# Attention slot schedule, row-maximum load order, weight-split subtraction and expert-ring reload pacing

A Trainium2 kernel in raw Bass, reviewed for correctness before it was run.

## The reference

~~~python
import numpy as np
import jax
import jax.numpy as jnp
def _softmax(x, axis=-1):
    return jax.nn.softmax(x, axis=axis)
def _gelu(x):
    return jax.nn.gelu(x, approximate=True)
def _silu(x):
    return jax.nn.silu(x)
def _sigmoid(x):
    return jax.nn.sigmoid(x)
def _layernorm(x, axis=-1, eps=1e-05):
    m = jnp.mean(x, axis=axis, keepdims=True)
    v = jnp.var(x, axis=axis, keepdims=True)
    return (x - m) / jnp.sqrt(v + eps)
def _scatter_add(tgt, idx, src, axis=0):
    return tgt.at[idx].add(src)
def _segment_sum(src, seg, n):
    return jax.ops.segment_sum(src, seg, n)
kernel_name = 'mk_adj_ffn_d2_adj_r2_f5fae4'
def setup_inputs(seed: int=0):
    np.random.seed(seed)
    _w = jnp.asarray
    def _rec_inputs():
        import jax
        import jax.numpy as jnp
        _gk = jax.random.key(seed)
        x = -0.0002928 + 1 * jax.random.normal(jax.random.fold_in(_gk, 1), (1354, 256), jnp.float32)
        _w = (1.0 + jnp.arange(1354, dtype=jnp.float32)) ** (-0.5)
        _w = _w / _w.mean()
        _pij = jnp.clip(0.0014771 * _w[:, None] * _w[None, :], 0.0, 1.0)
        _a = jax.random.uniform(jax.random.fold_in(_gk, 2), (1354, 1354)) < _pij
        _a = jnp.logical_or(_a, jnp.eye(1354, dtype=bool))
        _af = _a.astype(jnp.float32)
        _af = _af * jax.random.uniform(jax.random.fold_in(_gk, 3), (1354, 1354), jnp.float32, 0.05, 1)
        adj = _af
        return (x, adj)
    x, adj = _rec_inputs()
    def _L0_gnn_setup():
        import jax, jax.numpy as jnp
        import numpy as np
        N = 4096
        D = 256
        key = jax.random.key(seed)
        k1, k2 = jax.random.split(key)
        inp = jax.random.normal(k1, (N, D), dtype=jnp.float32)
        A = jax.random.uniform(k2, (N, N), dtype=jnp.float32)
        W = jnp.ones((D,), dtype=jnp.float32)
        return {'input': inp, 'A': A, 'W': W}
    _L0_gnn_all = _L0_gnn_setup()
    _L0_gnn_in = {k: v for k, v in _L0_gnn_all.items() if k in ('W',)}
    del _L0_gnn_all
    def _L0_ffn_setup():
        import jax, jax.numpy as jnp
        import numpy as np
        D_MODEL = 256
        D_FF = 1024
        N_HEADS = 8
        N_EXPERTS = 8
        TOP_K = 2
        CAPACITY_FACTOR = 1.6
        BATCH = 2048
        SEQ = 16
        LN_EPS = 1e-05
        def _layernorm(x, g, b):
            mu = x.mean(-1, keepdims=True)
            var = ((x - mu) ** 2).mean(-1, keepdims=True)
            return (x - mu) * jax.lax.rsqrt(var + LN_EPS) * g + b
        def _moe(xf, router_w, router_b, w1, b1, w2, b2):
            T = xf.shape[0]
            probs = jax.nn.softmax(xf @ router_w + router_b, axis=-1)
            _, topk_idx = jax.lax.top_k(probs, TOP_K)
            capacity = int(np.ceil(T * CAPACITY_FACTOR / N_EXPERTS))
            out = jnp.zeros_like(xf)
            tok = jnp.arange(T)
            for i in range(N_EXPERTS):
                mask = (topk_idx == i).any(-1)
                pos = jnp.where(mask, tok, T)
                sel = jnp.sort(pos)[:capacity]
                xi = xf[jnp.minimum(sel, T - 1)]
                hi = jax.nn.gelu(xi @ w1[i] + b1[i], approximate=False)
                yi = hi @ w2[i] + b2[i]
                out = out.at[sel].set(yi, mode='drop')
            return out
        key = jax.random.key(seed)
        ks = jax.random.split(key, 24)
        s = 0.02
        d, f, e = (D_MODEL, D_FF, N_EXPERTS)
        inp = {'x': jax.random.normal(ks[0], (BATCH, SEQ, d), dtype=jnp.float32), 'ln1_g': jnp.ones((d,), jnp.float32), 'ln1_b': jnp.zeros((d,), jnp.float32), 'ln2_g': jnp.ones((d,), jnp.float32), 'ln2_b': jnp.zeros((d,), jnp.float32), 'wq': jax.random.normal(ks[1], (d, d)) * s, 'bq': jnp.zeros((d,)), 'wk': jax.random.normal(ks[2], (d, d)) * s, 'bk': jnp.zeros((d,)), 'wv': jax.random.normal(ks[3], (d, d)) * s, 'bv': jnp.zeros((d,)), 'wo': jax.random.normal(ks[4], (d, d)) * s, 'bo': jnp.zeros((d,)), 'router_w': jax.random.normal(ks[5], (d, e)) * s, 'router_b': jnp.zeros((e,)), 'w1': jax.random.normal(ks[6], (e, d, f)) * s, 'b1': jnp.zeros((e, f)), 'w2': jax.random.normal(ks[7], (e, f, d)) * s, 'b2': jnp.zeros((e, d))}
        return inp
    _L0_ffn_all = _L0_ffn_setup()
    _L0_ffn_in = {k: v for k, v in _L0_ffn_all.items() if k in ('ln1_g', 'ln1_b', 'ln2_g', 'ln2_b', 'wq', 'bq', 'wk', 'bk', 'wv', 'bv', 'wo', 'bo', 'router_w', 'router_b', 'w1', 'b1', 'w2', 'b2')}
    del _L0_ffn_all
    def _L1_gnn_setup():
        import jax, jax.numpy as jnp
        import numpy as np
        N, IN_DIM, OUT_DIM = (4096, 256, 256)
        ALPHA = 0.2
        EPS = 1e-09
        key = jax.random.key(seed)
        k1, k2, k3, k4, k5 = jax.random.split(key, 5)
        feat = jax.random.normal(k1, (N, IN_DIM), dtype=jnp.float32)
        counting_attn = jax.random.uniform(k2, (N, N), dtype=jnp.float32)
        W = jax.random.normal(k3, (IN_DIM, OUT_DIM), dtype=jnp.float32) / np.sqrt(IN_DIM)
        attn_l = jax.random.normal(k4, (OUT_DIM, 1), dtype=jnp.float32) * 0.1
        attn_r = jax.random.normal(k5, (OUT_DIM, 1), dtype=jnp.float32) * 0.1
        return {'feat': feat, 'counting_attn': counting_attn, 'W': W, 'attn_l': attn_l, 'attn_r': attn_r}
    _L1_gnn_all = _L1_gnn_setup()
    _L1_gnn_in = {k: v for k, v in _L1_gnn_all.items() if k in ('W', 'attn_l', 'attn_r')}
    del _L1_gnn_all
    def _L1_ffn_setup():
        import jax, jax.numpy as jnp
        import numpy as np
        NUM_EXPERTS = 8
        TOP_K = 2
        HIDDEN = 256
        INTERMEDIATE = 1024
        BATCH, SEQ = (8, 1024)
        key = jax.random.key(seed)
        ks = jax.random.split(key, 7)
        s_in = 1.0 / np.sqrt(HIDDEN)
        s_mid = 1.0 / np.sqrt(INTERMEDIATE)
        return {'x': jax.random.normal(ks[0], (BATCH, SEQ, HIDDEN), jnp.float32), 'Wg': jax.random.normal(ks[1], (HIDDEN, NUM_EXPERTS), jnp.float32) * s_in, 'bg': jnp.zeros((NUM_EXPERTS,), jnp.float32), 'W1': jax.random.normal(ks[2], (NUM_EXPERTS, HIDDEN, INTERMEDIATE), jnp.float32) * s_in, 'b1': jnp.zeros((NUM_EXPERTS, INTERMEDIATE), jnp.float32), 'W2': jax.random.normal(ks[3], (NUM_EXPERTS, INTERMEDIATE, HIDDEN), jnp.float32) * s_mid, 'b2': jnp.zeros((NUM_EXPERTS, HIDDEN), jnp.float32)}
    _L1_ffn_all = _L1_ffn_setup()
    _L1_ffn_in = {k: v for k, v in _L1_ffn_all.items() if k in ('Wg', 'bg', 'W1', 'b1', 'W2', 'b2')}
    del _L1_ffn_all
    return {'x': x, 'adj': adj, 'L0_gnn_W': _L0_gnn_in['W'], 'L0_ffn_ln1_g': _L0_ffn_in['ln1_g'], 'L0_ffn_ln1_b': _L0_ffn_in['ln1_b'], 'L0_ffn_ln2_g': _L0_ffn_in['ln2_g'], 'L0_ffn_ln2_b': _L0_ffn_in['ln2_b'], 'L0_ffn_wq': _L0_ffn_in['wq'], 'L0_ffn_bq': _L0_ffn_in['bq'], 'L0_ffn_wk': _L0_ffn_in['wk'], 'L0_ffn_bk': _L0_ffn_in['bk'], 'L0_ffn_wv': _L0_ffn_in['wv'], 'L0_ffn_bv': _L0_ffn_in['bv'], 'L0_ffn_wo': _L0_ffn_in['wo'], 'L0_ffn_bo': _L0_ffn_in['bo'], 'L0_ffn_router_w': _L0_ffn_in['router_w'], 'L0_ffn_router_b': _L0_ffn_in['router_b'], 'L0_ffn_w1': _L0_ffn_in['w1'], 'L0_ffn_b1': _L0_ffn_in['b1'], 'L0_ffn_w2': _L0_ffn_in['w2'], 'L0_ffn_b2': _L0_ffn_in['b2'], 'L1_gnn_W': _L1_gnn_in['W'], 'L1_gnn_attn_l': _L1_gnn_in['attn_l'], 'L1_gnn_attn_r': _L1_gnn_in['attn_r'], 'L1_ffn_Wg': _L1_ffn_in['Wg'], 'L1_ffn_bg': _L1_ffn_in['bg'], 'L1_ffn_W1': _L1_ffn_in['W1'], 'L1_ffn_b1': _L1_ffn_in['b1'], 'L1_ffn_W2': _L1_ffn_in['W2'], 'L1_ffn_b2': _L1_ffn_in['b2']}
def reference(x, adj, L0_gnn_W, L0_ffn_ln1_g, L0_ffn_ln1_b, L0_ffn_ln2_g, L0_ffn_ln2_b, L0_ffn_wq, L0_ffn_bq, L0_ffn_wk, L0_ffn_bk, L0_ffn_wv, L0_ffn_bv, L0_ffn_wo, L0_ffn_bo, L0_ffn_router_w, L0_ffn_router_b, L0_ffn_w1, L0_ffn_b1, L0_ffn_w2, L0_ffn_b2, L1_gnn_W, L1_gnn_attn_l, L1_gnn_attn_r, L1_ffn_Wg, L1_ffn_bg, L1_ffn_W1, L1_ffn_b1, L1_ffn_W2, L1_ffn_b2):
    import jax
    import jax.numpy as jnp
    def _L0_gnn_ref(input, A, W):
        import jax, jax.numpy as jnp
        import numpy as np
        N = 4096
        D = 256
        hidden = input * W
        return A @ hidden
    def _L0_ffn_ref(x, ln1_g, ln1_b, ln2_g, ln2_b, wq, bq, wk, bk, wv, bv, wo, bo, router_w, router_b, w1, b1, w2, b2):
        import jax, jax.numpy as jnp
        import numpy as np
        D_MODEL = 256
        D_FF = 1024
        N_HEADS = 8
        N_EXPERTS = 8
        TOP_K = 2
        CAPACITY_FACTOR = 1.6
        BATCH = 2048
        SEQ = 16
        LN_EPS = 1e-05
        def _layernorm(x, g, b):
            mu = x.mean(-1, keepdims=True)
            var = ((x - mu) ** 2).mean(-1, keepdims=True)
            return (x - mu) * jax.lax.rsqrt(var + LN_EPS) * g + b
        def _moe(xf, router_w, router_b, w1, b1, w2, b2):
            T = xf.shape[0]
            probs = jax.nn.softmax(xf @ router_w + router_b, axis=-1)
            _, topk_idx = jax.lax.top_k(probs, TOP_K)
            capacity = int(np.ceil(T * CAPACITY_FACTOR / N_EXPERTS))
            out = jnp.zeros_like(xf)
            tok = jnp.arange(T)
            for i in range(N_EXPERTS):
                mask = (topk_idx == i).any(-1)
                pos = jnp.where(mask, tok, T)
                sel = jnp.sort(pos)[:capacity]
                xi = xf[jnp.minimum(sel, T - 1)]
                hi = jax.nn.gelu(xi @ w1[i] + b1[i], approximate=False)
                yi = hi @ w2[i] + b2[i]
                out = out.at[sel].set(yi, mode='drop')
            return out
        B, S, D = x.shape
        dk = D // N_HEADS
        h = _layernorm(x, ln1_g, ln1_b)
        q = (h @ wq + bq).reshape(B, S, N_HEADS, dk)
        k = (h @ wk + bk).reshape(B, S, N_HEADS, dk)
        v = (h @ wv + bv).reshape(B, S, N_HEADS, dk)
        scores = jnp.einsum('bqhd,bkhd->bhqk', q, k) / np.sqrt(dk).astype(np.float32)
        attn = jax.nn.softmax(scores, axis=-1)
        ctx = jnp.einsum('bhqk,bkhd->bqhd', attn, v).reshape(B, S, D)
        x = x + ctx @ wo + bo
        h2 = _layernorm(x, ln2_g, ln2_b)
        moe_out = _moe(h2.reshape(-1, D), router_w, router_b, w1, b1, w2, b2)
        return x + moe_out.reshape(B, S, D)
    def _L1_gnn_ref(feat, counting_attn, W, attn_l, attn_r):
        import jax, jax.numpy as jnp
        import numpy as np
        N, IN_DIM, OUT_DIM = (4096, 256, 256)
        ALPHA = 0.2
        EPS = 1e-09
        h = feat @ W
        a1 = h @ attn_l
        a2 = h @ attn_r
        a = jax.nn.leaky_relu(a1 + a2.T, ALPHA)
        a = a - jnp.max(a, axis=1, keepdims=True)
        nomi = jnp.exp(a) * counting_attn
        deno = jnp.sum(nomi, axis=1, keepdims=True)
        a_nor = nomi / (deno + EPS)
        ret = jax.nn.elu(a_nor @ h)
        return ret
    def _L1_ffn_ref(x, Wg, bg, W1, b1, W2, b2):
        import jax, jax.numpy as jnp
        import numpy as np
        NUM_EXPERTS = 8
        TOP_K = 2
        HIDDEN = 256
        INTERMEDIATE = 1024
        BATCH, SEQ = (8, 1024)
        B, S, H = x.shape
        xf = x.reshape(B * S, H)
        logits = xf @ Wg + bg
        probs = jax.nn.softmax(logits, axis=-1)
        _, top_idx = jax.lax.top_k(probs, TOP_K)
        mask = jnp.any(top_idx[:, :, None] == jnp.arange(NUM_EXPERTS)[None, None, :], axis=1)
        comb = probs * mask.astype(probs.dtype)
        out = jnp.zeros_like(xf)
        for e in range(NUM_EXPERTS):
            h = jax.nn.gelu(xf @ W1[e] + b1[e])
            y = h @ W2[e] + b2[e]
            out = out + comb[:, e:e + 1] * y
        return out.reshape(B, S, H)
    x = x + _L0_gnn_ref(_layernorm(x, axis=-1), adj, L0_gnn_W)
    x = x + _L0_ffn_ref(_layernorm(x, axis=-1)[None], L0_ffn_ln1_g, L0_ffn_ln1_b, L0_ffn_ln2_g, L0_ffn_ln2_b, L0_ffn_wq, L0_ffn_bq, L0_ffn_wk, L0_ffn_bk, L0_ffn_wv, L0_ffn_bv, L0_ffn_wo, L0_ffn_bo, L0_ffn_router_w, L0_ffn_router_b, L0_ffn_w1, L0_ffn_b1, L0_ffn_w2, L0_ffn_b2)[0]
    x = x + _L1_gnn_ref(_layernorm(x, axis=-1), adj, L1_gnn_W, L1_gnn_attn_l, L1_gnn_attn_r)
    x = x + _L1_ffn_ref(_layernorm(x, axis=-1)[None], L1_ffn_Wg, L1_ffn_bg, L1_ffn_W1, L1_ffn_b1, L1_ffn_W2, L1_ffn_b2)[0]
    return x
_drawn_inputs = setup_inputs
def setup_inputs(seed=0):
    import zlib
    import numpy as np
    out = dict(_drawn_inputs(seed))
    spreads = {'L0_gnn_W': (1.0, 0.2),
     'L0_ffn_ln1_g': (1.0, 0.6),
     'L0_ffn_ln1_b': (0.0, 0.77),
     'L0_ffn_ln2_g': (1.0, 0.2),
     'L0_ffn_ln2_b': (0.0, 0.287),
     'L0_ffn_bq': (0.0, 0.8),
     'L0_ffn_bk': (0.0, 2.0),
     'L0_ffn_bv': (0.0, 0.436),
     'L0_ffn_bo': (0.0, 0.283),
     'L0_ffn_router_b': (0.0, 0.1),
     'L0_ffn_b1': (0.0, 0.584),
     'L0_ffn_b2': (0.0, 0.366),
     'L1_ffn_bg': (0.0, 0.363),
     'L1_ffn_b1': (0.0, 0.748),
     'L1_ffn_b2': (0.0, 0.509)}
    factors = {'L0_ffn_wq': 8.0,
     'L0_ffn_wk': 8.0,
     'L0_ffn_wv': 7.384,
     'L0_ffn_wo': 2.88,
     'L1_gnn_attn_l': 3.589}
    for name, (base, spread) in spreads.items():
        noise = np.random.default_rng([zlib.crc32(name.encode()), seed]).standard_normal(out[name].shape)
        drawn = base * np.exp(spread * noise) if base else spread * noise
        out[name] = jnp.asarray(drawn.astype(out[name].dtype))
    for name, factor in factors.items():
        out[name] = (out[name] * factor).astype(out[name].dtype)
    return out
~~~

## The kernel before

This version passed the check below.

Parts that the change does not touch are left out, as marked.

~~~python
from contextlib import ExitStack
import numpy as np
import concourse.bass as bass
from concourse import mybir
F32 = mybir.dt.float32
F32R = mybir.dt.float32r
BF16 = mybir.dt.bfloat16
I32 = mybir.dt.int32
ALU = mybir.AluOpType
ACT = mybir.ActivationFunctionType
AX_X = mybir.AxisListType.X
P = 128
N = 1354
D = 256
DT = D // P
T = -(-N // P)
NP = T * P
LAST = N - (T - 1) * P
H = 8
DK = D // H
QC = 452
QB = 4
THIRDS = 3
COVER = THIRDS * QC
PARTS = (4, 4, 3)
NC4 = NP // QB
KB = 3
KC = 452
E = 8
F = 1024
FT = F // P
CAP = int(np.ceil(N * 1.6 / E))
CAPP = CAP + CAP % 2
CT = -(-CAPP // P)
CREM = CAPP - (CT - 1) * P
# ... lines 36 to 38 left out
ROW = D + 1 + E
AWAY = 4096.0
WCOLS = DT * F + FT * D + FT + DT
# ... lines 42 to 44 left out
RING = 4
SPLIT = 1024
PIECES = 8
SLOTCOLS = 2 * B1AT
LO1 = DT * F
AT2 = 2 * DT * F
FAR = 1.0e6
UNDER = -87.3365
EPS = 1e-5
SCALE = float(1.0 / np.sqrt(np.float32(DK)))
GA = 8
GB = T - GA
X_PARTS = ((0, 4), (4, 8), (8, T))
C_ID = 0
C_TRI = C_ID + P
C_VALID = C_TRI + P
C_LT = C_VALID + T
C_OFF = C_LT + E * E
C_LE = C_OFF + E
C_K = C_LE + E * E
C_TILE = C_K + T
C_TOK = C_TILE + TILES1 + 1
C_SPARE = C_TOK + T
C_END = C_SPARE + 1
V_G1, V_B1, V_G2, V_B2, V_BQ, V_BK = (2 * i for i in range(6))
V_RB, V_GB = 12, 13
V_END = 14
# ... lines 72 to 87 left out
def build_program(nc, a, out):
    with ExitStack() as ctx:
# ... lines 90 to 93 left out
        def place(name, shape, dtype=F32, parts=P):
            offsets[name] = cursor[0]
            size = int(np.prod(shape)) * (2 if dtype == BF16 else 4)
            t = nc.alloc_sbuf_tensor_at(name, [parts] + list(shape), dtype, offset=cursor[0])
            cursor[0] += -(-size // 32) * 32
# ... lines 99 to 153 left out
        arena = cursor[0]
        assert arena + RING * SLOTCOLS * 4 <= top, (arena, top)
        w_ring = place("w_ring", [RING, SLOTCOLS], F32R)
        half_l1 = arena + RING // 2 * SLOTCOLS * 4
        cursor[0] = arena
        adj0 = [place(f"adj0_{i}", [NP]) for i in range(3)]
# ... lines 160 to 182 left out
        m_rows = place("m_rows", [P], F32R, 2 * T)
        part_hi = place("part_hi", [SPLIT], F32R)
        cursor[0] = offsets["lgt"]
        part = [place(f"part{i}", [SPLIT]) for i in range(2)]
        cursor[0] = offsets["lgt"]
        part_lo = [place(f"part_lo{i}", [SPLIT], F32R) for i in range(2)]
        assert cursor[0] <= offsets["mask"]
        cursor[0] = offsets["expo0"]
# ... lines 191 to 257 left out
        ps = ctx.enter_context(nc.psum_tensor("ps", [P, 8, 512], F32))
# ... lines 259 to 262 left out
        def scratch(name, shape):
            return nc.dram_tensor(name, shape, F32, kind="Internal").ap()
# ... lines 265 to 268 left out
        def sem(name):
            return ctx.enter_context(nc.semaphore(name))
# ... lines 271 to 347 left out
        WAL_DONE, MAX_TURNED, MAX_SPREAD, COMB_TURNED = 1, 2, 3, 4
# ... lines 349 to 366 left out
        s_w1 = sem("w_ring_half_loaded")
        s_ring = sem("w_ring_reloaded")
        s_part = [sem(f"weight_part_loaded{i}") for i in range(2)]
        s_part_split = sem("weight_part_split_step")
        s_hi_out = sem("weight_part_high_written")
        s_lo_out = [sem(f"weight_part_low_written{i}") for i in range(2)]
# ... lines 373 to 388 left out
        s_goal = sem("row_goals_ready")
        s_sum0 = sem("sums_begun")
        s_sum = sem("tile_added_to_sums")
        s_combt = sem("comb_t_ready")
        s_b2 = sem("b2_products_done")
        s_x2 = sem("layer0_tile_summed")
        s_out = sem("output_written")
        s_b2_add = sem("b2_added")
        qk_chunks = [(hi_d, lo_d, mt, c) for mt in range(DT) for hi_d, lo_d in ((q_hi_d, q_lo_d), (k_hi_d, k_lo_d))
                     for c in range(QB)]
        HALF = len(qk_chunks) // 2
        def qk_bank(n):
            return n if n < HALF else 3 + (n - HALF) % 5
        def qk_pieces(n):
            hi_d, lo_d, mt, c = qk_chunks[n]
            if hi_d is q_hi_d or c < QB - 1:
                return ((0, NC4, qk_bank(n)),)
            return ((0, N - c * NC4, qk_bank(n)), (N - c * NC4, NC4, qk_bank(n - c)))
        def qk_bias(n):
            hi_d, lo_d, mt, c = qk_chunks[n]
            v = (V_BQ if hi_d is q_hi_d else V_BK) + mt
            return vecs[:, v:v + 1]
        w_l0_b2 = [b[:, FT:FT + DT] for b in b_l0]
        W1 = slice(0, DT * F)
        W2 = slice(DT * F, B1AT)
        hg_flat = u_or_h[:, 0:T * D]
        UNITS = THIRDS * T
        CHUNKS = T * KB
        WTS = 16 * 8
        PARTS1 = E * B1AT // SPLIT
        PRIMED = 1
        primed = [s_exp, s_av, s_cr, *s_cout, s_h0, s_hlo, s_y0_ps, s_yt, s_yo_ps, s_yo, *s_ys,
                  s_g1, s_y1_ps, s_y1, s_ring]
        block = ctx.enter_context(nc.Block())
        GROUPS = [range(third * T + sum(PARTS[:n]), third * T + sum(PARTS[:n + 1]))
                  for third in range(H * THIRDS) for n in range(len(PARTS))]
        TURN = [(h + 1) * CHUNKS + h + min(2, (H - 1 - h) * CHUNKS) for h in range(H)]
        SLOTS = H * CHUNKS + H
        def chunk_of(slot):
            return divmod(slot - sum(at < slot for at in TURN), CHUNKS)
        FILL = TURN[0] + 7
        BESIDE = 4
        AHEAD = 8
        def slots_by(phase):
            return min(SLOTS, FILL + -(-SLOTS * (phase + 1) // len(GROUPS)) + min(phase + 1, AHEAD))
        YT_AT = 3
        @block.sync
        def _(sp):
            for n, (lo, hi) in enumerate(X_PARTS):
                sp.dma_start(x_res[:, lo:hi, :], a["x"][lo * P:hi * P, :].rearrange("(t p) d -> p t d", p=P)).then_inc(s_x[n], 16)
            sp.dma_start(const[:, :], a["const"]).then_inc(s_const, 16)
            sp.dma_start(rows[:, :, :].rearrange("p a d -> p (a d)"),
                         a["rows"].partition_broadcast(P)).then_inc(s_const, 16)
            adj = a["adj_t"].rearrange("(t p) n -> t p n", p=P)
            for j in range(3):
                sp.dma_start(adj0[j][:, :], adj[j]).then_inc(s_adj0[j], 16)
            for name, dst in (("vecs", vecs[:, :]), ("w_attn", w_attn[:, :, :, :]), ("w_graph", w_graph[:, :, 0:D]),
                              ("w_graph_t", w_graph_t[:, :, :]), ("attn_lr", attn_lr[:, :, :]),
                              ("w_router", w_router[:, :, :, :]), ("b2_l1", b2_l1[:, :])):
                sp.dma_start(dst, a[name]).then_inc(s_wts, 16)
            sp.dma_start(b1_l1[:, :, :], a["w_l1"][:, :, B1AT:W1COLS]).then_inc(s_wts, 16)
            def load_row(slots, loaded, readers, j, k):
                sp.wait_ge(readers, j - 2)
                sp.dma_start(slots[k][:, :], adj[j]).then_inc(loaded[k], 16)
            for j in range(3, T):
                load_row(adj0, s_adj0, s_alo, j, j % 3)
            sp.wait_ge(s_zero, 1)
            sp.dma_start(xs0_d.rearrange("(k p) d -> p k d", p=P),
                         zeros[:, None, 0:D].to_broadcast([P, SLOTS0 // P, D])).then_inc(s_zfill, 16)
            sp.dma_start(xs1_d.rearrange("(k p) d -> p k d", p=P),
                         zeros[:, None, :].to_broadcast([P, TILES1, ROW])).then_inc(s_zfill, 16)
            sp.dma_start(sum_d[NP:NP + P, :], zeros[:, 0:D]).then_inc(s_zfill, 16)
            sp.wait_ge(s_g0_row, T)
            for e in range(2):
                sp.dma_start(w_l0[e][:, :], a["w_l0"][e]).then_inc(s_w0[e], 16)
            def store_qk(n):
                hi_d, lo_d, mt, c = qk_chunks[n]
                there = (slice(mt * P, mt * P + P), slice(c * NC4, c * NC4 + NC4))
                sp.wait_ge(s_qk_hi, n + 1)
                sp.dma_start(hi_d[there], proj_hi[n % 3].bitcast(F32)[:, :]).then_inc(s_qk_out[n % 3], 16)
# ... lines 469 to 476 left out
            def load_stack(h):
                k, rows_at = h % 3, slice(h * DK, (h + 1) * DK)
                for b, src in enumerate((q_hi_d, q_hi_d, q_lo_d)):
                    sp.dma_start(q_st[k].bitcast(F32)[b * DK:(b + 1) * DK, :], src[rows_at, :]).then_inc(s_stack[k], 16)
                for b, src in enumerate((k_hi_d, k_lo_d, k_hi_d)):
                    sp.dma_start(k_st[k].bitcast(F32)[b * DK:(b + 1) * DK, :], src[rows_at, :]).then_inc(s_stack[k], 16)
            def load_values(k, h):
                sp.dma_start(v_st[k][:, :, 0:DK], v_all[:, :, h * DK:(h + 1) * DK]).then_inc(s_v_st[k], 16)
            def load_max(h):
                sp.wait_ge(s_mx, TURN[h] + 1)
                sp.dma_start(q_st[h % 3].bitcast(F32)[3 * DK:3 * DK + 2, :].rearrange("c (t p) -> c t p", p=P),
                             m_rows.bitcast(F32)[:, :]).then_inc(s_mload[h % 3], 16)
            load_stack(0)
            load_stack(1)
            sp.wait_ge(s_v, T)
            load_values(0, 0)
            load_values(1, 1)
            for n in range(HALF, 2 * HALF):
                store_qk(n)
            load_max(0)
            load_stack(2)
            def store_third(h, third):
                rows_at = slice((h % 4) * DK, (h % 4 + 1) * DK)
                cols = slice(third * QC, (third + 1) * QC)
                n = h * THIRDS + third
                if n == 0:
                    sp.wait_ge(s_pad, 1)
                sp.wait_ge(s_cr, PRIMED + n + 1)
                for b, dst in enumerate((ctx_even, den_even, ctx_odd, den_odd)):
                    sp.dma_start(dst[rows_at, h // 4, cols],
                                 ctx_raw[n % 2][b * DK:(b + 1) * DK, :]).then_inc(s_cout[n % 2], 16)
            for h in range(H):
                if h >= 1:
                    if h + 2 < H:
                        if h + 2 == H // 2:
                            stored(2 * HALF)
                        sp.wait_ge(s_s2, h * UNITS)
                        load_stack(h + 2)
                    store_third(h - 1, 2)
                    if h + 1 < H:
                        load_values((h + 1) % 2, h + 1)
                store_third(h, 0)
                store_third(h, 1)
                if h + 1 < H:
                    load_max(h + 1)
            store_third(H - 1, 2)
            def load_xs0(k, e):
                sp.dma_start(xs0[k][:, 0:CT - 1, :], xs0_d[bass.ds(e * CAPP, (CT - 1) * P), :]
                             .rearrange("(c p) d -> p c d", p=P)).then_inc(s_xs0[k], 16)
                sp.dma_start(xs0[k][0:CREM, CT - 1, :],
                             xs0_d[bass.ds(e * CAPP + (CT - 1) * P, CREM), :]).then_inc(s_xs0[k], 16)
            sp.wait_ge(s_scat, 16 * T)
            load_xs0(0, 0)
            load_xs0(1, 1)
            def experts(i, last):
                for k in range(2):
                    e = i * 2 + k
                    if not last:
                        sp.wait_ge(s_w1lo, e + 1)
                        sp.wait_ge(s_w2lo, e + 1)
                        sp.dma_start(w_l0[k][:, :], a["w_l0"][bass.ds(e + 2, 1), :, :]
                                     .rearrange("a p n -> p (a n)")).then_inc(s_w0[k], 16)
                        sp.wait_ge(s_xt_ps, e + 1)
                        load_xs0(k, e + 2)
                    sp.wait_ge(s_yo, PRIMED + e + 1)
                    sp.dma_start(ys0_d[bass.ds(e * CAPP, (CT - 1) * P), :].rearrange("(c p) d -> p c d", p=P),
                                 y0[k][:, 0:CT - 1, :]).then_inc(s_ys[k], 16)
                    sp.dma_start(ys0_d[bass.ds(e * CAPP + (CT - 1) * P, CREM), :],
                                 y0[k][0:CREM, CT - 1, :]).then_inc(s_ys[k], 16)
            with sp.Fori(0, E // 2 - 1) as i:
                experts(i, False)
            experts(E // 2 - 1, True)
            sp.wait_ge(s_y0_ps, PRIMED + E)
            for j in range(3):
                sp.dma_start(adj1[j][:, :], adj[j]).then_inc(s_adj1[j], 16)
            for t in range(T):
                sp.wait_ge(s_gath[t], 16)
            sp.wait_ge(s_hi_out, 16 * PARTS1)
            for k in range(2):
                sp.wait_ge(s_lo_out[k], 16 * (PARTS1 // 2))
            sp.dma_start(w_ring.bitcast(F32)[:, RING // 2:RING, :], w_split_d[:, RING // 2:RING, :]).then_inc(s_w1, 16)
            with sp.Fori(0, (T - 3) // 3) as i:
                for k in range(3):
                    load_row(adj1, s_adj1, s_w, i * 3 + (3 + k), k)
            for j in range(3 + (T - 3) // 3 * 3, T):
                load_row(adj1, s_adj1, s_w, j, j % 3)
            sp.wait_ge(s_z, T)
            sp.dma_start(w_ring.bitcast(F32)[:, 0:RING // 2, :], w_split_d[:, 0:RING // 2, :]).then_inc(s_w1, 16)
            sp.wait_ge(s_b2_add, T)
            sp.dma_start(sum_d[0:NP, :].rearrange("(t p) d -> p t d", p=P), x_res[:, :, :]).then_inc(s_sum0, 16)
            sp.wait_ge(s_te, 1)
            sp.wait_ge(s_w1, 32)
            for e in range(RING, E):
                due = sp.value_load(ends_due[0:1, e - RING:e - RING + 1], min_val=PRIMED + 1, max_val=PRIMED + TILES1)
                sp.wait_ge(s_y1_ps, due)
                for c in range(PIECES):
                    cols = slice(c * SLOTCOLS // PIECES, (c + 1) * SLOTCOLS // PIECES)
                    sp.dma_start(w_ring.bitcast(F32)[:, e - RING, cols], w_split_d[:, e, cols]).then_inc(s_ring, 16)
                    sp.wait_ge(s_ring, PRIMED + 16 * ((e - RING) * PIECES + c + 1))
            sp.wait_ge(s_sum, 16 * TILES1)
            even = N // 64 * 64
            sp.dma_start(out[0:even, :].rearrange("(a b) d -> a (b d)", a=64),
                         sum_d[0:even, :].rearrange("(a b) d -> a (b d)", a=64)).then_inc(s_out, 16)
            sp.dma_start(out[even:N, :], sum_d[even:N, :]).then_inc(s_out, 16)
            sp.wait_ge(s_out, 2 * 16)
        @block.gpsimd
        def _(pool):
            for s in primed:
                pool.sem_inc(s, PRIMED)
            pool.memset(zeros[:, :], 0.0).then_inc(s_zero, 1)
            pool.memset(ones[:, :], 1.0).then_inc(s_ones, 1)
            pool.memset(v_all[:, T - 1, :], 0.0).then_inc(s_vz, 1)
            for k in range(2):
                pool.memset(v_st[k][:, 0:T - 1, DK:2 * DK], 1.0).then_inc(s_vz, 1)
                pool.memset(v_st[k][:, T - 1, DK:2 * DK], 0.0).then_inc(s_vz, 1)
            pool.wait_ge(s_vz, 5)
            for k in range(2):
                pool.memset(v_st[k][0:LAST, T - 1, DK:2 * DK], 1.0).then_inc(s_vz, 1)
            for k in range(3):
                pool.memset(k_st[k].bitcast(F32)[3 * DK:3 * DK + 2, :], 1.0).then_inc(s_kone, 1)
            pool.wait_ge(s_vz, 7)
            pool.wait_ge(s_kone, 3)
            for n in range(HALF, 2 * HALF):
                pool.wait_ge(s_qk_hi, n + 1)
                pool.tensor_tensor(proj_lo[n % 3][:, :], proj[n % 3][:, :], proj_hi[n % 3].bitcast(F32)[:, :],
                                   ALU.subtract).then_inc(s_qk_lo, 1)
            pool.memset(ctx_even[:, :, COVER:NP], 0.0).then_inc(s_pad, 1)
            def load_part(n):
                e, c = divmod(n, B1AT // SPLIT)
                if n >= 2:
                    pool.wait_ge(s_lo_out[n % 2], 16 * (n // 2))
                pool.dma_start(part[n % 2][:, :], a["w_l1"][:, e, c * SPLIT:(c + 1) * SPLIT]).then_inc(s_part[n % 2], 16)
            def split_rows(n, low):
                e, c = divmod(n, B1AT // SPLIT)
                if c < DT * F // SPLIT:
                    return w_split_d[:, e, LO1 * low + c * SPLIT:LO1 * low + (c + 1) * SPLIT]
                at = AT2 + 2 * (c * SPLIT - DT * F)
                return w_split_d[:, e, at:at + 2 * SPLIT].rearrange("p (f b n) -> p f b n", b=2, n=D)[:, :, low, :]
            def shaped(n, tile):
                c = n % (B1AT // SPLIT)
                return tile[:, :] if c < DT * F // SPLIT else tile[:, :].rearrange("p (f n) -> p f n", n=D)
            load_part(0)
            for n in range(PARTS1):
                k = n % 2
                pool.wait_ge(s_part[k], 16 * (n // 2 + 1))
                if n:
                    pool.wait_ge(s_hi_out, 16 * n)
                pool.tensor_copy(part_hi[:, :], part[k][:, :]).then_inc(s_part_split, 1)
                pool.wait_ge(s_part_split, 2 * n + 1)
                pool.dma_start(split_rows(n, 0), shaped(n, part_hi.bitcast(F32))).then_inc(s_hi_out, 16)
                if n + 1 < PARTS1:
                    load_part(n + 1)
                pool.tensor_tensor(part_lo[k][:, :], part[k][:, :], part_hi.bitcast(F32)[:, :],
                                   ALU.subtract).then_inc(s_part_split, 1)
                pool.wait_ge(s_part_split, 2 * n + 2)
                pool.dma_start(split_rows(n, 1), shaped(n, part_lo[k].bitcast(F32))).then_inc(s_lo_out[k], 16)
            pool.wait_ge(s_hi_out, 16 * PARTS1)
            pool.wait_ge(s_zfill, 48)
            pool.wait_ge(s_norm_dve, normed_dve(3))
            pool.wait_ge(s_norm_act, normed_act(3))
            pool.wait_ge(s_idx, 1)
            for t in range(T):
                pool.indirect_dma_start(
                    out=xs0_d[:, :], out_offset=bass.IndirectOffsetOnAxis(ap=idx[:, 0, t:t + 1], axis=0),
                    in_=nat[:, t, :], in_offset=None, bounds_check=SLOTS0 - 1, oob_is_err=False).then_inc(s_scat, 16)
            pool.wait_ge(s_u2, T)
            pool.tensor_tensor(x_res[:, :, :], x_res[:, :, :], u[:, :, :], ALU.add).then_inc(s_x1u, 1)
            pool.wait_ge(s_scat, 16 * T)
            pool.memset(nat[:, :, :], 0.0).then_inc(s_gz, 1)
            pool.wait_ge(s_gz, 1)
            for k in range(2):
                pool.wait_ge(s_ys[k], PRIMED + 32 * (E // 2))
            for t in range(T):
                pool.indirect_dma_start(
                    out=nat[:, t, :], out_offset=None, in_=ys0_d[:, :],
                    in_offset=bass.IndirectOffsetOnAxis(ap=idx[:, 0, t:t + 1], axis=0),
                    bounds_check=SLOTS0 - 1, oob_is_err=False).then_inc(s_gath[t], 16)
            pool.wait_ge(s_norm_dve, normed_dve(5))
            pool.wait_ge(s_norm_act, normed_act(5))
            for n in range(2):
                pool.wait_ge(s_idx, 2 + n)
                for t in range(T):
                    pool.indirect_dma_start(
                        out=xs1_d[:, :], out_offset=bass.IndirectOffsetOnAxis(ap=idx[:, n, t:t + 1], axis=0),
                        in_=sent[:, t, :], in_offset=None, bounds_check=SLOTS1 - 1,
                        oob_is_err=False).then_inc(s_scat1, 16)
            def load_rows1(t):
                if t >= 3:
                    pool.wait_ge(s_x1_ps, t - 2)
                    pool.wait_ge(s_goal, t - 2)
# ... lines 667 to 682 left out
        def _(act):
# ... lines 684 to 686 left out
            def turned(r, g, b):
                for n in range(3):
                    lo, hi = 4 * n * P, min(4 * n + 4, T) * P
                    act.wait_ge(s_tr, 6 * r + 2 * n + 1)
                    if g is None:
                        act.activation(nt[:, 0, lo:hi], ps[:, 2 * n, 0:hi - lo], ACT.Identity).then_inc(s_tr_act, 1)
                    else:
                        act.activation(nt[:, 0, lo:hi], ps[:, 2 * n, 0:hi - lo], ACT.Identity,
                                       bias=vecs[:, b:b + 1], scale=vecs[:, g:g + 1]).then_inc(s_tr_act, 1)
# ... lines 696 to 712 left out
            def qk_high(n):
# ... lines 714 to 716 left out
                for lo, hi, bank in qk_pieces(n):
                    if n >= HALF:
                        act.activation(proj[n % 3][:, lo:hi], ps[:, bank, 0:hi - lo], ACT.Identity, bias=qk_bias(n))
                    last = act.activation(proj_hi[n % 3][:, lo:hi], ps[:, bank, 0:hi - lo], ACT.Identity, bias=qk_bias(n))
                last.then_inc(s_qk_hi, 1)
            for n in range(HALF):
                qk_high(n)
# ... lines 724 to 764 left out
            def expert0(i, k, first=False, more=True):
                e = i * 2 + k
                act.wait_ge(s_w1lo, e + 1)
                for f in range(FT):
# ... lines 769 to 772 left out
                    if f == YT_AT and not first:
                        rows_out(e - 1, 1 - k, i * 32 if k else i * 32 - 32)
                if more:
                    act.wait_ge(s_y0_ps, PRIMED + e)
                    weights_high(1 - k, i * 16 + (16 if k == 0 else 32))
                act.wait_ge(s_y0_ps, PRIMED + e + 1)
                act.wait_ge(s_yo_ps, PRIMED + e)
                for c in range(DT):
                    last = act.activation(y0_t[:, c, :], ps[:, 4 + c, 0:CAPP], ACT.Identity, bias=w_l0_b2[k][:, c:c + 1])
                last.then_inc(s_yt, 1)
            expert0(0, 0, first=True)
            expert0(0, 1)
# ... lines 785 to 800 left out
            for n in range(3):
                lo, hi = 4 * n * P, min(4 * n + 4, T) * P
                for c in range(2):
                    act.wait_ge(s_clip, 2 * n + c + 1)
# ... lines 805 to 817 left out
            for n in range(2):
                act.wait_ge(s_elu, n + 1)
                lo, hi = ((0, GA), (GA, T))[n]
                ef = hg_flat[:, lo * D:hi * D] if n else elu_exp[:, :]
                act.activation(ef, ef, ACT.Exp).then_inc(s_eexp, 1)
            root(6)
# ... lines 824 to 828 left out
            def gelu1(t, k, first=False):
# ... lines 830 to 833 left out
                for f in range(FT):
                    last = act.activation(h1[:, f, :], ps[:, 4 + f // 4, (f % 4) * P:(f % 4 + 1) * P],
                                          ACT.Gelu_apprx_tanh, bias=b1_l1[:, bass.ds(e, 1), f])
                last.then_inc(s_h1f, 1)
                act.wait_ge(s_h1f, t + 1)
                if not first:
# ... lines 840 to 848 left out
        def _(pe):
            def turn(r, k, src=nat):
                for n in range(3):
                    pe.wait_ge(s_norm_dve, normed_dve(k, min(4 * n + 3, T - 1)))
                    pe.wait_ge(s_norm_act, normed_act(k, min(4 * n + 3, T - 1)))
                    for c in range(DT):
                        for t in range(4 * n, min(4 * n + 4, T)):
                            last = pe.transpose(ps[:, 2 * n + c, (t - 4 * n) * P:(t - 4 * n + 1) * P],
                                                src[:, t, c * P:(c + 1) * P], ident)
                        last.then_inc(s_tr, 1)
            def turned(r):
                pe.wait_ge(s_tr_act, 3 * r + 3)
# ... lines 861 to 880 left out
            def qk_product(n):
                hi_d, lo_d, mt, c = qk_chunks[n]
                w = w_attn[:, 0 if hi_d is q_hi_d else 1, :, :]
                if n >= HALF + 5:
                    pe.wait_ge(s_qk_hi, n - 4)
# ... lines 886 to 891 left out
            for t in range(T):
                if t < 8:
                    pe.wait_ge(s_qk_lo, 4 * (t // 4) + 4)
                else:
                    pe.wait_ge(s_v, t - 7)
                for kt in range(DT):
# ... lines 898 to 900 left out
            def fill_slot(i):
                if i >= 3:
                    pe.wait_ge(s_mx, i - 2)
                if i in TURN:
                    pe.wait_ge(s_hl, TURN.index(i) + 1)
                    pe.transpose(ps[0:2 * T, i % 3, 0:P], m_hl.bitcast(F32)[:, :], ident).then_inc(s_s1, 1)
                else:
                    h, n = chunk_of(i)
                    if n == 0:
# ... lines 910 to 928 left out
            def group_values(group):
# ... lines 930 to 935 left out
                for g in group:
                    if g % T == T - 1:
                        values(g, 0, 0, QC // 2)
                        values(g, 1, QC // 2, QC).then_inc(s_av, 1)
                    else:
                        values(g, g % T % 2, 0, QC).then_inc(s_av, 1)
            pe.wait_ge(s_v, T)
# ... lines 943 to 953 left out
            for j, group in enumerate(GROUPS):
                slots = list(range(slots_by(j - 1) if j else FILL, slots_by(j)))
                for g in GROUPS[j + 1] if j + 1 < len(GROUPS) else ():
                    if slots:
                        fill_slot(slots.pop(0))
# ... lines 959 to 962 left out
            for t in range(T):
                pe.wait_ge(s_ctx, 2 + min((t * P + P - 1) // QC, THIRDS - 1))
                if t >= 8:
                    pe.wait_ge(s_u2, t - 7)
# ... lines 967 to 994 left out
            def xs_in(k, e, need):
                pe.wait_ge(s_xs0[k], need)
                pe.wait_ge(s_xt, e)
                for c in range(DT):
                    for s in range(CT):
                        w = P if s < CT - 1 else CREM
                        mm = pe.transpose(ps[:, c, s * P:s * P + w], xs0[k][0:w, s, c * P:(c + 1) * P],
                                          const[0:w, C_ID:C_ID + w])
                mm.then_inc(s_xt_ps, 1)
            def exact(out, k, at, hi, lo, first, last):
                w_cols = slice(at, at + P)
                pe.matmul(out, w_hi[k][:, w_cols], hi, start=first, stop=False)
                pe.matmul(out, w_hi[k][:, w_cols], lo, start=False, stop=False)
                return pe.matmul(out, w_lo[k][:, w_cols], hi, start=False, stop=last)
            def rows_out(e):
                pe.wait_ge(s_yt, PRIMED + e + 1)
                pe.wait_ge(s_yo, PRIMED + e)
                for s in range(CT):
                    w = P if s < CT - 1 else CREM
                    for c in range(DT):
                        mm = pe.transpose(ps[0:w, 6 + s // 2, (s % 2) * D + c * P:(s % 2) * D + (c + 1) * P],
                                          y0_t[:, c, s * P:s * P + w], ident)
                mm.then_inc(s_yo_ps, 1)
            def expert0(i, k, first=False, more=True):
# ... lines 1019 to 1029 left out
                if more:
                    xs_in(1 - k, e + 1, i * 32 + (32 if k == 0 else 64))
                pe.wait_ge(s_w2lo, e + 1)
                for c in range(DT):
# ... lines 1034 to 1119 left out
            def up1(t):
                slot_of = pe.value_load(tile_slot[0:1, bass.ds(t, 1)], min_val=0, max_val=RING - 1)
                need = pe.value_load(tile_need[0:1, bass.ds(t, 1)], min_val=PRIMED, max_val=PRIMED + 16 * PIECES * (E - RING))
                pe.wait_ge(s_ring, need)
                pe.wait_ge(s_x1t, t + 1)
                pe.wait_ge(s_h1pre, t)
# ... lines 1126 to 1175 left out
        def _(dve):
# ... lines 1177 to 1197 left out
            def normed(src, dst, masked=False):
# ... lines 1199 to 1201 left out
                for t in range(0, T, 2):
                    last = apply(t, src, dst)
                    if masked and t == T - 1:
                        step(last)
                        last = dve.tensor_scalar(dst[:, t, :], dst[:, t, :], valid[:, t:t + 1], None, ALU.mult)
                    last.then_inc(s_norm_dve, 1)
            def turned(r, g, b):
                for n in range(3):
# ... lines 1210 to 1224 left out
            for t in range(T):
# ... lines 1226 to 1228 left out
                step(dve.tensor_copy(hid_hi[:, t, :], nat[:, t, :]))
                dve.tensor_tensor(hid_lo[:, t, :], nat[:, t, :], hid_hi.bitcast(F32)[:, t, :], ALU.subtract).then_inc(s_hid, 1)
                dve.wait_ge(s_ahi, t + 1)
                dve.tensor_tensor(adj_lo[t % 2][:, :], adj0[t % 3][:, :], adj_hi[t % 2].bitcast(F32)[:, :],
                                  ALU.subtract).then_inc(s_alo, 1)
            dve.tensor_copy(tri_b[:, :], const[:, C_TRI:C_TRI + P])
            dve.wait_ge(s_ones, 1)
# ... lines 1236 to 1257 left out
            def qk_low(n):
                dve.wait_ge(s_qk_hi, n + 1)
                for lo, hi, bank in qk_pieces(n):
                    last = dve.scalar_tensor_tensor(out=proj_lo[n % 3][:, lo:hi], in0=ps[:, bank, 0:hi - lo], scalar=qk_bias(n),
                                                    in1=proj_hi[n % 3].bitcast(F32)[:, lo:hi], op0=ALU.add, op1=ALU.subtract)
                last.then_inc(s_qk_lo, 1)
            for n in range(HALF):
                qk_low(n)
# ... lines 1266 to 1282 left out
            def neg_max(h, i):
# ... lines 1284 to 1288 left out
                dve.scalar_tensor_tensor(out=m_hl[:, T:2 * T], in0=negm[:, :], scalar=-1.0, in1=m_hl.bitcast(F32)[:, 0:T],
                                         op0=ALU.mult, op1=ALU.subtract).then_inc(s_hl, 1)
            def normalize(c, cols, placed):
                for n in placed:
# ... lines 1293 to 1363 left out
            def xs_t(e):
                dve.wait_ge(s_xt_ps, e + 1)
                for c in range(DT):
                    last = dve.tensor_scalar(xs_t_all[:, c, :], ps[:, c, 0:CAPP], vecs[:, V_G2 + c:V_G2 + c + 1],
                                             vecs[:, V_B2 + c:V_B2 + c + 1], ALU.mult, ALU.add)
                last.then_inc(s_xs_f, 1)
                dve.wait_ge(s_xs_f, e + 1)
                dve.tensor_copy(xs_hi[:, :, :], xs_t_all[:, :, :]).then_inc(s_xs_hi, 1)
                dve.wait_ge(s_xs_hi, e + 1)
                dve.tensor_tensor(xs_lo[:, :, :], xs_t_all[:, :, :], xs_hi.bitcast(F32)[:, :, :],
                                  ALU.subtract).then_inc(s_xt, 1)
            def first_low(e, k):
                dve.wait_ge(s_whi, e * 2 + 1)
                dve.tensor_copy(b_l0[k][:, :], w_l0[k][:, B1AT:WCOLS])
                dve.tensor_tensor(w_lo[k][:, W1], w_l0[k][:, W1], w_hi[k].bitcast(F32)[:, W1],
                                  ALU.subtract).then_inc(s_w1lo, 1)
            def second_low(e, k):
                dve.wait_ge(s_whi, e * 2 + 2)
                dve.tensor_tensor(w_lo[k][:, W2], w_l0[k][:, W2], w_hi[k].bitcast(F32)[:, W2],
                                  ALU.subtract).then_inc(s_w2lo, 1)
            def expert0(i, k, more=True):
                e = i * 2 + k
                for f in range(FT):
# ... lines 1387 to 1391 left out
                    dve.tensor_tensor(h_lo[:, f, :], h0[f % 2][:, :], h_hi.bitcast(F32)[:, f, :],
                                      ALU.subtract).then_inc(s_hlo, 1)
                if more:
                    xs_t(e + 1)
# ... lines 1396 to 1429 left out
            step(dve.tensor_copy(a_all[:, :], ps[:, 6, 0:1]))
            dve.tensor_scalar(agap[:, :], a12[:, :, 1], a_all[:, :], None, ALU.subtract).then_inc(s_am, 1)
            for n in range(3):
                lo, hi = 4 * n * P, min(4 * n + 4, T) * P
                dve.wait_ge(s_a1, n + 1)
                for c in range(2):
                    dve.tensor_scalar(pq_rows[:, c, lo:hi], ps[:, 3 + n, 0:hi - lo], a_all[:, :], 0.0,
                                      ALU.add, (ALU.min, ALU.max)[c]).then_inc(s_clip, 1)
            dve.wait_ge(s_pq, 6)
            def weigh(j, k, loaded):
# ... lines 1440 to 1460 left out
            def elu(n, lo, hi):
# ... lines 1462 to 1464 left out
                xf = x_res[:, lo:hi, :].rearrange("p t d -> p (t d)")
                dve.tensor_scalar(ef, zf, 0.0, None, ALU.min).then_inc(s_elu, 1)
                dve.wait_ge(s_eexp, n + 1)
                step(dve.scalar_tensor_tensor(out=zf, in0=zf, scalar=0.0, in1=ef, op0=ALU.max, op1=ALU.add))
# ... lines 1469 to 1524 left out
            step(dve.tensor_scalar(loads, texp[:, :], 1.0 - RING, 0.0, ALU.add, ALU.max))
            dve.tensor_scalar(tile_need[:, :], loads, 16.0 * PIECES, float(PRIMED), ALU.mult, ALU.add).then_inc(s_te, 1)
            dve.wait_ge(s_small, COMB_TURNED)
            for n in range(3):
                lo, hi = 4 * n * P, min(4 * n + 4, T) * P
                last = dve.tensor_copy(comb_t[:, lo:hi], ps[0:E, n, 0:hi - lo])
            last.then_inc(s_combt, 1)
            for t in range(T):
                dve.wait_ge(s_b2, t + 1)
# ... lines 1534 to 1543 left out
            def x1_split(t):
# ... lines 1545 to 1548 left out
                dve.wait_ge(s_x1hi, t + 1)
                dve.tensor_tensor(x1_lo[:, :, :], turned_x, x1_hi.bitcast(F32)[:, :, :], ALU.subtract).then_inc(s_x1t, 1)
            def h1_low(t, k):
                dve.wait_ge(s_h1, t + 1)
                dve.tensor_tensor(h1_lo[k][:, :, :], h1[:, :, :], h1_hi[k].bitcast(F32)[:, :, :],
                                  ALU.subtract).then_inc(s_h1lo, 1)
            def h1_copy(t):
                dve.wait_ge(s_h1_ps, t + 1)
# ... lines 1557 to 1605 left out
def kernel(**inputs):
# ... lines 1607 to 1635 left out
    aps = {k: nc.dram_tensor(k, v.shape, mybir.dt.from_np(v.dtype), kind="ExternalInput").ap() for k, v in arrays.items()}
    out = nc.dram_tensor("out", (N, D), F32, kind="ExternalOutput").ap()
# ... lines 1638 to 1640 left out
~~~

## The change

The change tightens the schedule of the attention block and of the layer-1 expert weights. Row-maximum transposes for heads after the first, except the last, move to four slots past their head's last chunk, the score-maximum work may run up to 14 slots ahead, and the next head's maxima are loaded before the current head's middle context third is stored. GpSimd's low-part subtraction is cut into two halves so that each instruction is shorter. The reload of an expert's ring slot keeps two pieces in flight instead of waiting for each piece, and still waits for the whole slot before the next expert.

~~~diff
--- before.py
+++ after.py
@@ -421,15 +421,15 @@
                   s_g1, s_y1_ps, s_y1, s_ring]
         block = ctx.enter_context(nc.Block())
         GROUPS = [range(third * T + sum(PARTS[:n]), third * T + sum(PARTS[:n + 1]))
                   for third in range(H * THIRDS) for n in range(len(PARTS))]
-        TURN = [(h + 1) * CHUNKS + h + min(2, (H - 1 - h) * CHUNKS) for h in range(H)]
+        TURN = [(h + 1) * CHUNKS + h + min(4 if h else 2, (H - 1 - h) * CHUNKS) for h in range(H)]
         SLOTS = H * CHUNKS + H
         def chunk_of(slot):
             return divmod(slot - sum(at < slot for at in TURN), CHUNKS)
         FILL = TURN[0] + 7
         BESIDE = 4
-        AHEAD = 8
+        AHEAD = 14
         def slots_by(phase):
             return min(SLOTS, FILL + -(-SLOTS * (phase + 1) // len(GROUPS)) + min(phase + 1, AHEAD))
         YT_AT = 3
         @block.sync
@@ -515,11 +515,11 @@
                     store_third(h - 1, 2)
                     if h + 1 < H:
                         load_values((h + 1) % 2, h + 1)
                 store_third(h, 0)
-                store_third(h, 1)
                 if h + 1 < H:
                     load_max(h + 1)
+                store_third(h, 1)
             store_third(H - 1, 2)
             def load_xs0(k, e):
                 sp.dma_start(xs0[k][:, 0:CT - 1, :], xs0_d[bass.ds(e * CAPP, (CT - 1) * P), :]
                              .rearrange("(c p) d -> p c d", p=P)).then_inc(s_xs0[k], 16)
@@ -571,9 +571,11 @@
                 sp.wait_ge(s_y1_ps, due)
                 for c in range(PIECES):
                     cols = slice(c * SLOTCOLS // PIECES, (c + 1) * SLOTCOLS // PIECES)
                     sp.dma_start(w_ring.bitcast(F32)[:, e - RING, cols], w_split_d[:, e, cols]).then_inc(s_ring, 16)
-                    sp.wait_ge(s_ring, PRIMED + 16 * ((e - RING) * PIECES + c + 1))
+                    if 0 < c < PIECES - 1:
+                        sp.wait_ge(s_ring, PRIMED + 16 * ((e - RING) * PIECES + c))
+                sp.wait_ge(s_ring, PRIMED + 16 * (e - RING + 1) * PIECES)
             sp.wait_ge(s_sum, 16 * TILES1)
             even = N // 64 * 64
             sp.dma_start(out[0:even, :].rearrange("(a b) d -> a (b d)", a=64),
                          sum_d[0:even, :].rearrange("(a b) d -> a (b d)", a=64)).then_inc(s_out, 16)
@@ -625,10 +627,12 @@
                 pool.wait_ge(s_part_split, 2 * n + 1)
                 pool.dma_start(split_rows(n, 0), shaped(n, part_hi.bitcast(F32))).then_inc(s_hi_out, 16)
                 if n + 1 < PARTS1:
                     load_part(n + 1)
-                pool.tensor_tensor(part_lo[k][:, :], part[k][:, :], part_hi.bitcast(F32)[:, :],
-                                   ALU.subtract).then_inc(s_part_split, 1)
+                for half in (slice(0, SPLIT // 2), slice(SPLIT // 2, SPLIT)):
+                    last = pool.tensor_tensor(part_lo[k][:, half], part[k][:, half], part_hi.bitcast(F32)[:, half],
+                                              ALU.subtract)
+                last.then_inc(s_part_split, 1)
                 pool.wait_ge(s_part_split, 2 * n + 2)
                 pool.dma_start(split_rows(n, 1), shaped(n, part_lo[k].bitcast(F32))).then_inc(s_lo_out[k], 16)
             pool.wait_ge(s_hi_out, 16 * PARTS1)
             pool.wait_ge(s_zfill, 48)
~~~

## The check

The check is the build for the chip, then a run in the instruction-level simulator with its race detector on. The run must end, and the outputs must be finite and agree with the reference within bounds. The ways it can end:

A. it passes
B. a data race: two accesses to the same memory (SBUF, PSUM or DRAM) that nothing orders, a PSUM bank conflict among them
C. a semaphore race: a wait that different increments can meet, or an increment or clear that is not ordered with a wait and can change what the wait sees
D. deadlock or hang: instructions wait on each other for ever, whether the build finds the cycle, the simulator stops, or the run times out
E. NaN or inf turns up in an output or on the way
F. wrong values: finite, but they differ from the reference by more than the check allows
G. a read of memory that was never written or still holds another tile's data, or an access out of bounds
H. the build refuses the kernel: no space, an operand or instruction that the hardware rules do not allow, or a check of the builder such as low-precision accumulation
I. the chip stops the program with an error

## The review, before the run

**1. Ring reload, `s_ring` (least trusted).** The old loop waited for each piece before issuing the next, so only one DMA was ever pending on `s_ring`.

Take e = RING, where the base is PRIMED = 1. Piece 0 is issued with no wait. Piece 1 is issued, then SP waits for `PRIMED + 16 * ((e - RING) * PIECES + c)`, which is 17. At that moment two DMAs are pending on one semaphore, 32 increments in all, and nothing orders them. Piece 0 alone can meet the wait, piece 1 alone can, and so can a mixture of their 16 per-engine increments.

The same holds at c = 2..6: 16·(c+1) increments have been issued against a wait for 16·c. The Trainium skill's DMA page says that completion is not FIFO per issuing engine, and that an intermediate value shared by two DMAs in flight does not tell which one landed.

No data hangs on these waits. The pieces write disjoint 1024-column ranges of a slot already freed by `sp.wait_ge(s_y1_ps, due)`. The final `PRIMED + 16 * (e - RING + 1) * PIECES` needs all eight pieces. PE's `need` is a whole multiple of 128 above PRIMED, and SP waits for each such total before it issues the next expert's pieces, so it is unambiguous too. The values in the ring would be right.

A detector that judges the wait itself still has an ambiguous one. The rest of the visible kernel avoids this form: `s_part` and `s_lo_out` are pairs, `s_adj0[j]` is per slot, and `s_gath[t]` is one semaphore per gather even on one queue. Semaphores shared by several DMAs, such as `s_zfill`, `s_scat` and `s_out`, are visibly waited on only at their totals. That suggests queue order is not accepted as an ordering.

**2. Slot schedule.** CHUNKS = 33, SLOTS = 272, FILL = 42, 72 groups.
- For h = 1..6, TURN[h] = 34h+37. TURN[7] = 271 is the last slot, so `chunk_of` stays a bijection.
- For h = 3..6, TURN[h] is issued in phase 9h−6; TURN[2] is issued in phase 13 and TURN[7] in phase 56. Head h's scores begin in phase 9h−1, so the maximum arrives in time. TURN[1] = 71 falls in phase 6, before phase 8.
- Head h+2's first slot is 34h+67, reached in phase 9h+2 (phase 12 for h = 1). Its stack needs `s_s2 >= h * UNITS`, which PE issues in phase 9h−2. PE does not block before the score that frees the stack.

**3. `load_max` before `store_third(h, 1)`.** `load_max(h+1)` waits for TURN[h+1]+1, produced around phase 9h+3 (phase 6 for h = 0). Third 1 finishes in about phase 9h+5, so SP is not held past need. `ctx_raw` has two buffers: third 2 needs third 0's store, which precedes the load. For `ctx_raw`, third 1's store gates only the next head's third 0. No cycle found. `q_st` rows 96–97 are free because `load_stack` for that slot already waited on the old head's scores.

**4. `m_hl` and `m_rows`.** The visible producer `neg_max(h, i)` increments `s_hl`, and PE waits on `TURN.index(i) + 1`. The offset changes only when PE consumes it. The body is partly out of view; a negative maximum overwritten by the next head's first complete tile is a small residual risk.

**5. GpSimd halves.** The two writes to `part_lo[k]` are disjoint. Only the second increments, so `s_part_split` still gets two per n and the waits 2n+1 and 2n+2 hold. The DMA relies on the second half's completion covering the first. ACT's `proj`/`proj_hi` pair in `qk_high` already uses that form. Reuse of `part_lo[k]` is still held by `s_lo_out[k]` in `load_part`.

**6. Safe.** Shapes, dtypes, allocation and arithmetic are unchanged. Splitting an elementwise subtraction changes no bits. No new uninitialised read appears.

Chances: A 27%, B 4%, C 61%, D 5%, E 0.5%, F 1.5%, G 0.5%, H 0.3%, I 0.2%.

Forecast: C.

## The result

The version failed with a semaphore race.

~~~text
SemaphoreRace: SP (I-690) waits for semaphore $223 w_ring_reloaded >= 17, which can be met by SP (I-687) (incremented it to 17) and also by SP (I-688) (incremented it to 33): on hardware the wait may pass after either.
~~~

## The repair

A later version passed the same check. Against the failing version:

~~~diff
--- before.py
+++ after.py
@@ -38,19 +38,19 @@
 SLOTS1 = TILES1 * P
 ROW = D + 1 + E
 AWAY = 4096.0
 WCOLS = DT * F + FT * D + FT + DT
 B1AT = DT * F + FT * D
 B2AT = B1AT + FT
 W1COLS = B2AT
 RING = 4
 SPLIT = 1024
-PIECES = 8
+PIECES = 3
 SLOTCOLS = 2 * B1AT
 LO1 = DT * F
 AT2 = 2 * DT * F
 FAR = 1.0e6
 UNDER = -87.3365
 EPS = 1e-5
 SCALE = float(1.0 / np.sqrt(np.float32(DK)))
 GA = 8
 GB = T - GA
@@ -566,21 +566,19 @@
             sp.dma_start(sum_d[0:NP, :].rearrange("(t p) d -> p t d", p=P), x_res[:, :, :]).then_inc(s_sum0, 16)
             sp.wait_ge(s_te, 1)
             sp.wait_ge(s_w1, 32)
             for e in range(RING, E):
                 due = sp.value_load(ends_due[0:1, e - RING:e - RING + 1], min_val=PRIMED + 1, max_val=PRIMED + TILES1)
                 sp.wait_ge(s_y1_ps, due)
                 for c in range(PIECES):
                     cols = slice(c * SLOTCOLS // PIECES, (c + 1) * SLOTCOLS // PIECES)
                     sp.dma_start(w_ring.bitcast(F32)[:, e - RING, cols], w_split_d[:, e, cols]).then_inc(s_ring, 16)
-                    if 0 < c < PIECES - 1:
-                        sp.wait_ge(s_ring, PRIMED + 16 * ((e - RING) * PIECES + c))
-                sp.wait_ge(s_ring, PRIMED + 16 * (e - RING + 1) * PIECES)
+                    sp.wait_ge(s_ring, PRIMED + 16 * ((e - RING) * PIECES + c + 1))
             sp.wait_ge(s_sum, 16 * TILES1)
             even = N // 64 * 64
             sp.dma_start(out[0:even, :].rearrange("(a b) d -> a (b d)", a=64),
                          sum_d[0:even, :].rearrange("(a b) d -> a (b d)", a=64)).then_inc(s_out, 16)
             sp.dma_start(out[even:N, :], sum_d[even:N, :]).then_inc(s_out, 16)
             sp.wait_ge(s_out, 2 * 16)
         @block.gpsimd
         def _(pool):
             for s in primed:
~~~

## Which parts matter

Each of these was run through the same check:

- only the part of the repair at lines 47 to 47 (from `PIECES = 8`) of the failing version: failed with a semaphore race, as before
- only the part of the repair at lines 575 to 577 (from `if 0 < c < PIECES - 1:`) of the failing version: passed the check

## Why

The fault is in SP's loop that reloads the ring for experts `range(RING, E)`. Each piece is one DMA that adds 16 to `s_ring`. The failing version issues a piece and then waits for the piece before it:

`if 0 < c < PIECES - 1:`
`sp.wait_ge(s_ring, PRIMED + 16 * ((e - RING) * PIECES + c))`

Take the first trip, e = RING, with PRIMED = 1 and PIECES = 8.

- c = 0: the first DMA is issued and the condition is false, so nothing waits. Its 16 takes `s_ring` from 1 to 17.
- c = 1: the second DMA is issued. SP then waits for 1 + 16·1 = 17 with both DMAs outstanding. The second one's 16 takes the count to 33.

These are the numbers in the message: a wait for `w_ring_reloaded >= 17`, I-687 "incremented it to 17" and I-688 "incremented it to 33". By the values, I-687 and I-688 are pieces 0 and 1 of the first reloaded expert, and I-690 is the wait at c = 1.

Both DMAs come from SP, but nothing orders the completion of one against the other. Either 16 brings the count to 17, so the wait does not say which piece landed. By the same arithmetic c = 2 to 6 have the form too: 16·(c+1) issued within the expert against a wait for 16·c. The message names only the first.

The old loop waited after each issue for `c + 1` pieces. That is everything issued so far, so no second DMA was ever pending, and the wait could be met only by the piece just issued.

The repair has two parts, and the runs of each alone separate them.

- Restoring `sp.wait_ge(s_ring, PRIMED + 16 * ((e - RING) * PIECES + c + 1))` inside the loop and dropping the two later waits passed by itself, with PIECES still 8. This is the cure. One DMA is in flight at a time, so each wait has one meaning. The ambiguity is removed, not hidden. The cost is the overlap of two pieces.
- `PIECES = 3` alone failed with a semaphore race as before. With three pieces the condition still holds at c = 1, so two DMAs are again pending against a wait for one. It also leaves the values sound: the slices of SLOTCOLS = 8192 still meet at 2730 and 5461, and `tile_need` is scaled by PIECES. It does not remove the fault; beside the restored wait it reduces the number of serial waits per expert from eight to three.

The remaining edits of the change stayed in the version that passed, untouched by the repair: `TURN`, `AHEAD`, the place of `load_max(h + 1)`, and the halved subtraction on GpSimd. They are not the cause.

Two other forms would address the same fault: alternating two semaphores by piece, so that each carries one pending DMA, or issuing all pieces and keeping only the wait for the slot's total. Neither was run. The alternating form would also change PE's wait, which reads `s_ring` as one count through `tile_need`.

The evidence does not settle whether the failing version would have given right values. No run of it went past the detector.

## On a chip

The ambiguity is real on the chip: the Trainium skill's DMA page says two DMAs in flight on one semaphore can fill each other's count. The visible code suggests no wrong data here, since the intermediate waits only pace SP, the pieces fill disjoint columns of a slot already freed through `s_y1_ps`, and the wait for the slot's total and PE's `need` require every piece. No run on a chip is shown.

## The review in hindsight

The review was right, in mechanism and in letter. The deciding step was counting issues against the wait at the first trip: "Piece 1 is issued, then SP waits for `PRIMED + 16 * ((e - RING) * PIECES + c)`, which is 17. At that moment two DMAs are pending on one semaphore, 32 increments in all". The tool named that same wait and those same two increments.

It also kept two questions apart. It argued from the code that no data hangs on the intermediate waits, and still asked whether the wait itself has a single meaning. Stopping at the first question would have led to a forecast of a pass. Its support from the rest of the kernel, that `s_zfill`, `s_scat` and `s_out` are visibly waited on only at their totals, agrees with the tool's refusal.

The clearances of the slot schedule, the earlier `load_max` and the GpSimd halves agree with the later version that kept them and passed.

## What to carry to other kernels

When a loop of DMAs on one semaphore is loosened from "wait for this piece" to "wait for the previous piece", compare the increments issued with the value waited for at each trip. If more is pending than the wait asks for, different DMAs can meet it, and the check refused such a wait here although no data appears to depend on it. Issuing from the same engine does not order completions; the Trainium skill's DMA page advises one semaphore per in-flight slot. Changing the number of pieces does not help while some wait still asks for less than has been issued on that count and the later DMA was issued without waiting for the ones counted.
